# A change to a kernel

A Trainium2 kernel in raw Bass. Each change is traced through the code before it is run; then its result is given, and at the end why.

## The inputs

The reference program's inputs, by name, type and shape:

~~~text
L0_attn_x: float32 [16, 512, 128]
L0_attn_Wq: float32 [128, 128]
L0_attn_bq: float32 [128]
L0_attn_Wk: float32 [128, 128]
L0_attn_bk: float32 [128]
L0_attn_Wv: float32 [128, 128]
L0_attn_bv: float32 [128]
L0_attn_Wo: float32 [128, 128]
L0_attn_bo: float32 [128]
L0_attn_phase: float32 [16, 3]
L0_attn_threshold: float32 []
L0_attn_temperature: float32 []
L0_ffn_weight: float32 [128, 128]
L0_ffn_bias: float32 [128]
~~~

## The kernel

This version passes the check below. Parts that the changes do not touch are left out, as marked.

~~~python
import math
from contextlib import ExitStack
import numpy as np
import concourse.bass as bass
from concourse import mybir
ALU = mybir.AluOpType
ACT = mybir.ActivationFunctionType
AX = mybir.AxisListType
F32 = mybir.dt.float32
BF16 = mybir.dt.bfloat16
F8 = mybir.dt.float8e4
NH, HD = 16, 8
B, L, H = 16, 512, 128
T = L // 128
NBLK = 4
BLK = H // NBLK
FUNCS = 6
NQ, QB = 4, 4
# ... lines 19 to 24 stand in the diff
QK_ROWS = TERMS * PART_ROWS
ALL_ROWS = QK_ROWS + 2
# ... lines 27 to 32 left out
LC = L // CH
# ... lines 34 to 53 left out
FIRST = dict(stats_ve=(0, 2, 4, 8), centre_ve=9, lnexp_act=10, rstd_ve=12, reduce_ve=14, scales_ve=16,
             to_grid_ve=17, from_grid_ve=19, turn_pe=(22, 24, 28, 32), xd_copy_act=(22, 24, 28, 32),
# ... lines 56 to 86 stand in the diff
    with ExitStack() as ctx:
        def sb(name, shape, dt):
            return ctx.enter_context(nc.sbuf_tensor(name, shape, dt))
        def ps(name, shape):
            return ctx.enter_context(nc.psum_tensor(name, shape, F32))
# ... lines 92 to 94 left out
        VX = sb("VX", [128, 2, QB, T, NH, HD + 1], F32)
        PART = sb("PART", [128, 8192], BF16)
        XC = sb("XC", [128, QB, T, H], F32)
        Q8 = [sb(f"Q8{f}", [128, QB, T, H], F8) for f in range(2)]
        XDT = [sb(f"XDT{f}", [128, L], F32) for f in range(2)]
        OTS = sb("OTS", [128, L], F32)
        WDT, WQ, WK, WV, WO = (sb(n, [128, H], F32) for n in ("WDT", "WQ", "WK", "WV", "WO"))
# ... lines 102 to 130 left out
        def big(at, size):
            return BIG[:, at:at + size]
        E = big(0, 16384).rearrange("p (s j k l) -> p s j k l", s=2, j=QB, k=T)
        LNM = big(16384, 4096).rearrange("p (s k l) -> p s k l", s=2, k=T)
        AT = big(20480, 4096).rearrange("p (s j t n) -> p s j t n", s=2, j=QB, t=T)
        X = [X0[:, :, :, :], big(24576, 2048).rearrange("p (j t n) -> p j t n", j=QB, t=T),
# ... lines 137 to 142 stand in the diff
        QF = PART[:, 1024:2048].bitcast(F32)
        KF = PART[:, 2048:3072].bitcast(F32)
        QPN = PART[:, 3072:6144].rearrange("p (a s l) -> p a s l", a=3, s=2)
        KP = PART[:, 6144:7680].rearrange("p (a l) -> p a l", a=3)
        XNTS = [XNT, OTS[:, :]]
# ... lines 148 to 150 left out
        KM = [PART[:, 0:4096].rearrange("p (h l) -> p h l", l=L),
              X3[:, :, :, :].rearrange("p j t n -> p (j t n)").bitcast(BF16).rearrange("p (h l) -> p h l", l=L)]
# ... lines 153 to 162 left out
        room = big(20480, 4096)
# ... lines 164 to 169 left out
        POS = room[:, 46 * LC:47 * LC]
        TRIG_D = nc.dram_tensor("trig_parts", [2, 3, FUNCS, NH, L], BF16).ap()
# ... lines 172 to 177 stand in the diff
        P_PS = ps("P_PS", [128, L])
        R_PS = ps("R_PS", [128, L])
        F_PS = ps("F_PS", [128, L])
        s = {}
        for n in """angles_in consts_in zero_set zeros_out ones_set con_set o_zero ident_made vx_ones
                w_grid w_turned bias_halved
                trig_v trig_args sines trig_q trig_k trig_out_q trig_out_k temp_ready val_ready sigmoids ln_mask
                xa_biased xn_ready xn_turned xnt_ready q_psum k_psum v_psum q_f k_f q_sq k_sq
# ... lines 186 to 191 stand in the diff
            s[n] = ctx.enter_context(nc.semaphore(n))
# ... lines 193 to 198 left out
        def past(count):
            return count > 0
# ... lines 201 to 210 left out
        def head_of(m):
            return HEAD_ORDER[m % NH]
# ... lines 213 to 218 left out
        def lnm_stored(engine, h):
            g = OUT_GROUP[h]
            engine.wait_ge(s[f"lnm_out_{g}"], 16 * GROUP_SIZE[g])
        def is_short(n):
            return n < NQ
        def x_of(n):
# ... lines 225 to 230 stand in the diff
        def calls_before(n, k):
            return sum(calls_of(i, k) for i in range(n))
        def epilogue_bank(n, j):
            return (F_PS, P_PS)[j % 2] if is_short(n) and n == NQ - 1 else F_PS
        def epilogue_turned(n, j):
            return XDT[1 - j % 2] if is_short(n) and n == NQ - 1 else XDT[1]
# ... lines 237 to 271 left out
        def load_stack(engine, m):
            n, h, slot = m // NH, head_of(m), m % 2
            if m >= 2:
                engine.wait_ge(s["s_ready"], STEPS * (m - 1))
# ... lines 276 to 296 left out
        def _(sp):
            def const(dst, src, slow=False, name="consts_in"):
                sp.dma_start(dst, src, allow_slow_non_contiguous=slow).then_inc(s[name], 16)
            def load_x(n):
                if not is_short(n):
                    sp.wait_ge(s["out_sent"], 16 * QB * n)
# ... lines 303 to 318 left out
            def store_mask(h):
                g = OUT_GROUP[h]
                sp.wait_ge(s["ln_mask"], MASK_ORDER.index(h) + 1)
                sp.dma_start(LNM_D[h], stage(h)).then_inc(s[f"lnm_out_{g}"], 16)
            def store_shift(n, j):
                g, ns = n * QB + j, 1 if j == QB - 1 else 2
                sp.wait_ge(s["bound_copied"], g - QB + 2)
                sp.dma_start(SHIFT_D[slot_of(n), j % 2, j:j + ns, :, :].rearrange("s h (t l) -> (h t) s l", t=T),
                             CB[:, 0:ns, :]).then_inc(s["bound_out"], 16)
            def load_mask(m):
                slot, h = m % 2, head_of(m)
                if is_short(m // NH):
                    sp.wait_ge(s["seeded"], T * (m - 1))
                    if m < NH:
# ... lines 333 to 338 stand in the diff
                sp.dma_start(out.rearrange("b (p t) h -> b p t h", t=T)[i * QB + j], x_of(n)[:, j, :, :])\
                  .then_inc(s["out_sent"], 16)
            def head(m):
                q, i = m // NH, m % NH
# ... lines 343 to 348 stand in the diff
                    load_stack(sp, m + 1)
# ... lines 350 to 355 left out
                if m == 3:
                    lnm_stored(sp, 15)
# ... lines 358 to 368 left out
            def general(n):
# ... lines 370 to 375 left out
                for i in range(NH):
                    m, u, slot = n * NH + i, (n - NQ) * NH + i, i % 2
                    sp.wait_ge(s["s_ready"], STEPS * (m - 1))
                    sp.wait_ge(s["seeded"], T * NQ * NH + STEPS * max(u - 1, 0))
# ... lines 380 to 426 left out
            sp.wait_ge(s["out_sent"], 16 * B)
# ... lines 428 to 435 left out
            with sp.If(sp.value_load(FLAG[0:1, 0:1], min_val=0, max_val=1) > 0):
                sp.wait_ge(s["out_sent"], 16 * 2 * B)
        @block.gpsimd
        def _(pool):
# ... lines 440 to 445 left out
            def add_bias(Y, bias, name):
                pool.tensor_tensor(Y, Y, bias[:, None, :].to_broadcast((128, T, H)), ALU.add).then_inc(s[name], 1)
# ... lines 448 to 511 left out
            pool.wait_ge(s["bound_copied"], 1)
# ... lines 513 to 516 left out
            pool.memset(VX[:, 1, :, :, :, HD:HD + 1], 1.0).then_inc(s["vx_ones"], 1)
# ... lines 518 to 543 left out
        def _(act):
# ... lines 545 to 557 left out
            def xd_copy0(n, j):
                act.wait_ge(s["xd_turned0"], n * QB + j + 1)
                if n in (2, 3):
                    act.wait_ge(s["ffn_psum0"], n * QB + j)
                    if j == 0:
                        act.wait_ge(s["y_psum"], QB * (n - 2))
# ... lines 564 to 586 left out
            def bound_exp(n, j):
                g = n * QB + j
                c = g - QB + 1
                act.wait_ge(s["bound_sq"], (c + 1) * 3)
# ... lines 591 to 593 left out
            def first_bound_exp():
                act.wait_ge(s["bound_sq"], 3)
# ... lines 596 to 598 left out
            def bound_copy(n, j):
# ... lines 600 to 604 left out
                ins.then_inc(s["bound_copied"], 1)
            def exp_step(m, k):
                act.wait_ge(s["s_ready"], STEPS * m + k + 1)
                j, pair = k // 2, k % 2
                if k == 0 and m < 2:
                    lnm_stored(act, (4, 9)[m])
                if j == 0 and m >= 2:
                    act.wait_ge(s["pv_done"], T * (m - 2) + 2 * pair + 2)
                act.activation(E[:, m % 2, j, 2 * pair:2 * pair + 2, :], S_PS[:, pair, :, :], ACT.Exp, scale=LOG_WEIGHT)\
# ... lines 614 to 627 stand in the diff
                    else:
                        act.wait_ge(s["norms_q"], QB * NQ)
                elif past(g):
                    act.wait_ge(s["y_psum"], g)
                if j < 2 and is_short(n) and n >= 1:
                    act.wait_ge(s["ffn_psum1"], n * QB)
                copy(epilogue_turned(n, j)[:, :], epilogue_bank(n, j)[:, :], "at_copied")
            def xd_copy1(n, j):
                g = n * QB + j
                act.wait_ge(s["xd_turned1"], g + 1)
                act.wait_ge(s["y_psum"], (n + 1) * QB)
# ... lines 639 to 656 left out
            def attention(q):
                for tick in range(TICKS):
# ... lines 659 to 669 left out
                    for j, c in enumerate(CHAINS[q]):
# ... lines 671 to 676 left out
                        if tick == c + SECOND[q]["sqrt_act"]:
                            bound_exp(q + 1, j)
                        if tick == c + SECOND[q]["bound_act"]:
                            bound_copy(q + 1, j)
                    if q < len(LATE):
                        for e, at in enumerate(LATE[q]):
                            if tick == at["lnexp_act"]:
                                lnexp(q + 2, 0, e)
                            if tick in at["xd_copy_act"]:
                                xd_copy0(q + 2, 2 * e + at["xd_copy_act"].index(tick))
# ... lines 687 to 694 stand in the diff
                            xd_copy1(q - 1, LAST[q]["xd_copy_act"].index(tick))
            def max_copy(n, h):
# ... lines 697 to 764 left out
        def _(ve):
            TT = ve.tensor_tensor
            ve.memset(OTS[:, :], 0.0).then_inc(s["zero_set"], 1)
# ... lines 768 to 864 left out
            def rstd(n, k, e):
# ... lines 866 to 870 left out
                n_(TT(a, r, r, ALU.mult))
                n_(ve.scalar_tensor_tensor(out=a, in0=a, scalar=-0.5, in1=v, op0=ALU.mult, op1=ALU.mult))
                n_(ve.scalar_tensor_tensor(out=r2, in0=a, scalar=1.5, in1=r, op0=ALU.add, op1=ALU.mult))
            def batches_of(n, f, e):
                w = QB // calls_of(n, 2 * f)
                return slice(e * w, (e + 1) * w)
            def tiles_of(n, f, e):
                w = QT_ // calls_of(n, 2 * f)
                return slice(e * w, (e + 1) * w)
# ... lines 880 to 892 stand in the diff
            def rows_of(n, f, e):
                return (centred(n, f, e).rearrange("p j t (b k) -> p (j t b) k", k=BLK),
                        Q8[f][:, batches_of(n, f, e)].rearrange("p j t (b k) -> p (j t b) k", k=BLK))
            def block_tops(n, f, e=0):
                c = quants(n, f, e, 1)
                top = SC[:, f, 0, tiles_of(n, f, e), :].rearrange("p t b -> p (t b)")
                c(ve.tensor_reduce(top, rows_of(n, f, e)[0], AX.X, ALU.max, apply_absolute_value=True))
            def block_scales(n, f, e=0):
# ... lines 901 to 905 left out
                c(ve.reciprocal(inv, scale), wait=False)
# ... lines 907 to 912 left out
            def to_grid(n, f, e=0):
                settle(ve)
                rows, grid = rows_of(n, f, e)
                TT(grid, rows, scale_of(n, f, e, 2), ALU.mult, saturate=False).then_inc(s[f"quant{f}"], 1)
            def from_grid(n, f, e=0):
# ... lines 918 to 920 left out
                TT(rows, grid, scale_of(n, f, e, 3), ALU.mult).then_inc(s[f"quant{f}"], 1)
            def add_ffn(n, f, j):
# ... lines 923 to 927 left out
                TT(xj, bank[:, :].rearrange("p (t n) -> p t n", t=T), xj, ALU.add).then_inc(s[f"ffn_added{f}"], 1)
            def stats1(n, j):
                ve.wait_ge(s["ffn_added0"], n * QB + j + 1)
# ... lines 931 to 962 left out
            def v_part(n, j):
# ... lines 964 to 968 left out
                ve.wait_ge(s["vx_ones"], 2 if is_short(n) and n > 0 else 1)
# ... lines 970 to 973 left out
            def k_top(n, j):
                g = n * QB + j
                ve.wait_ge(s["norms_k"], g + 1)
# ... lines 977 to 979 left out
            def bound_sq(n, j):
# ... lines 981 to 1018 left out
            def first_bounds_copy():
# ... lines 1020 to 1027 left out
                ve.sem_inc(s["bound_copied"], 1)
            def seed(m, pair):
                slot = m % 2
                if m > 0:
                    ve.wait_ge(s["e_ready"], STEPS * m - 1 + pair)
                if m >= 2:
                    ve.wait_ge(s[f"lnm_in{slot}"], 16 * (m // 2))
                else:
                    ve.wait_ge(s["ln_mask"], MASK_ORDER.index(head_of(m)) + 1)
                    ve.wait_ge(s["sigmoids"], 2 * HALF_TILES)
# ... lines 1038 to 1058 stand in the diff
                ve.wait_ge(s["xa_bo"], g + 1)
                xj = x_of(n)[:, j, :, :]
                TT(xj, epilogue_bank(n, j)[:, :].rearrange("p (t n) -> p t n", t=T), xj, ALU.add)\
                    .then_inc(s["x_after"], 1)
            def stats2(n, j):
                ve.wait_ge(s["x_after"], n * QB + j + 1)
                stats(n, 2, j)
            def attention(q):
# ... lines 1067 to 1073 stand in the diff
                        seed(m + 1, k - STEPS + 2)
            def background(q, tick):
                if q == 0:
                    if tick in FIRST["stats_ve"]:
                        stats0(1, FIRST["stats_ve"].index(tick))
                    if tick == FIRST["centre_ve"]:
                        centre(1, 0)
                    if tick == FIRST["rstd_ve"]:
                        rstd(1, 0, 0)
                    if tick == FIRST["reduce_ve"]:
# ... lines 1084 to 1120 left out
                if q < len(LATE):
                    for e, at in enumerate(LATE[q]):
# ... lines 1123 to 1133 left out
                        if tick == at["to_grid_ve"]:
                            to_grid(n, 0, e)
                        if tick == at["from_grid_ve"]:
                            from_grid(n, 0, e)
                        if tick in at["add_ve"]:
                            j = 2 * e + at["add_ve"].index(tick)
                            add_ffn(n, 0, j)
                        if tick in at["stats1_ve"]:
                            stats1(n, 2 * e + at["stats1_ve"].index(tick))
                        if tick == at["rstd1_ve"]:
# ... lines 1144 to 1149 stand in the diff
                        stats2(n, LAST[q]["stats_ve"].index(tick))
                    if tick == LAST[q]["centre_ve"]:
                        centre(n, 1)
                    if tick == LAST[q]["rstd_ve"]:
                        rstd(n, 2, 0)
                    if tick == LAST[q]["reduce_ve"]:
                        block_tops(n, 1)
                    if tick == LAST[q]["scales_ve"]:
                        block_scales(n, 1)
                    if tick == LAST[q]["to_grid_ve"]:
# ... lines 1160 to 1195 left out
            def row_maxima(n, h):
                u = (n - NQ) * NH + h
                for c in range(QB):
                    ve.wait_ge(s["max_scores"], u * QB + c + 1)
                    ve.tensor_reduce(MX[:, c, :], S_PS[:, :, :, :].rearrange("p a b l -> p (a b) l"),
                                     AX.X, ALU.max).then_inc(s["max_found"], 1)
# ... lines 1202 to 1206 left out
            def general(n):
# ... lines 1208 to 1219 left out
                for h in range(NH):
# ... lines 1221 to 1223 left out
                    for k in range(STEPS):
                        if k >= 2:
                            ve.wait_ge(s["e_ready"], STEPS * m + k - 1)
# ... lines 1227 to 1251 left out
            def first_square(j, q):
# ... lines 1253 to 1257 left out
                TT(SQR[:, i, :], F_, F_, ALU.mult).then_inc(s[f"{q}_sq"], 1)
# ... lines 1259 to 1303 left out
            ve.tensor_reduce(FLAGF[:, :], R_PS[0:1, 0:128], AX.X, ALU.max).then_inc(s["flag_found"], 1)
# ... lines 1305 to 1309 left out
        def _(pe):
            pe.wait_ge(s["ident_made"], 4)
            pe.wait_ge(s["w_grid"], 14)
            pe.transpose(P_PS[:, 0:H], XC[:, 1, 1, :], IDENT[:, :]).then_inc(s["w_turned"], 1)
            def turn(dst, src, name):
                for t in range(T):
                    mm = pe.transpose(dst[:, 128 * t:128 * t + 128], src[:, t, :], IDENT[:, :])
                mm.then_inc(s[name], 1)
            def rows_product(dst, lhsT, rhs, name):
                for t in range(T):
                    mm = pe.matmul(dst[:, 128 * t:128 * t + 128], lhsT[:, 128 * t:128 * t + 128], rhs[:, :],
                                   start=True, stop=True)
                mm.then_inc(s[name], 1)
            def turn_xd0(n, j):
                pe.wait_ge(s["quant0"], (calls_before(n, 0) + j * calls_of(n, 0) // QB + 1) * K_QUANT)
                if n in (2, 3):
                    pe.wait_ge(s["ffn_added0"], n * QB + j)
                    if j == 0:
                        pe.wait_ge(s["x_after"], QB * (n - 2))
                    if j == 2:
                        pe.wait_ge(s["ffn_added1"], QB * (n - 2))
                elif j >= 2:
                    pe.wait_ge(s["ffn_added0"], n * QB + j - 1)
                elif past(n):
                    pe.wait_ge(s["v_ready"], QB * n)
                    if not is_short(n):
                        pe.wait_ge(s["ffn_added1"], QB * n)
# ... lines 1337 to 1340 left out
            def turn_xn(n, j):
                g = n * QB + j
                pe.wait_ge(s["xn_ready"], (g + 1) * T)
                pe.wait_ge(s["ffn_added0"], (n + 1) * QB)
# ... lines 1345 to 1347 left out
                elif past(g):
                    pe.wait_ge(s["v_ready"], g)
                turn(chain_bank(n, j), XC[:, j, :, :], "xn_turned")
# ... lines 1351 to 1355 left out
                pe.matmul(chain_bank(n, j)[:, :], WK[:, :], XNTS[j % 2] if n == 0 else XNT, start=True, stop=True).then_inc(s["k_psum"], 1)
# ... lines 1357 to 1368 stand in the diff
                else:
                    pe.wait_ge(s["bound_copied"], g - QB + 1)
                pe.matmul((O_PS if n == 0 else R_PS)[0:NH, :], HSEL[:, :], SQR[:, 1, :], start=True, stop=True)\
                  .then_inc(s["norms_k"], 1)
            def norms_q(n, j):
                at = 80 * j if n == 0 else 0
                pe.wait_ge(s["k_top"], 2 * (n * QB + j) + 2)
                for t in range(T):
                    pe.matmul(R_PS[:, at + NH * t:at + NH * t + NH], SQR[:, 0, 128 * t:128 * t + 128], HSEL[:, :],
# ... lines 1378 to 1389 stand in the diff
                pe.wait_ge(s["bound_row"], 3)
# ... lines 1391 to 1393 left out
            def scores(m, k):
# ... lines 1395 to 1398 left out
                if j:
                    pe.wait_ge(s["e_ready"], STEPS * m + k - 1)
# ... lines 1401 to 1407 left out
            def weighted(m, kb):
                n, h = m // NH, head_of(m)
                if kb == 0:
# ... lines 1411 to 1413 left out
                    if past(m):
                        pe.wait_ge(s["o_copied"], m)
                pe.wait_ge(s["e_ready"], STEPS * m + STEPS - 1 + kb // 2)
                for j in range(QB):
                    mm = pe.matmul(O_PS[32 * j:32 * j + HD + 1, :], VX[:, slot_of(n), j, kb, h, :],
                                   E[:, m % 2, j, kb, :], start=kb == 0, stop=kb == T - 1)
# ... lines 1420 to 1434 stand in the diff
                        pe.wait_ge(s["ffn_added1"], QB * n)
# ... lines 1436 to 1451 stand in the diff
                pe.wait_ge(s["x_after"], (n + 1) * QB)
                if j == 0 and n + 3 < NQ:
                    pe.wait_ge(s["ffn_added0"], (n + 3) * QB + 2)
                if is_short(n) and n == NQ - 1:
                    if j >= 2:
# ... lines 1457 to 1469 stand in the diff
                    if tick in FIRST["ffn_pe"]:
                        ffn0(1, FIRST["ffn_pe"].index(tick))
                for j, c in enumerate(CHAINS[q]):
                    n = q + 1
                    if tick == c + SECOND[q]["turn_pe"]:
                        turn_xn(n, j)
                    if tick == c + SECOND[q]["q_pe"]:
                        project_q(n, j)
                    if tick == c + SECOND[q]["k_pe"]:
                        project_k(n, j)
# ... lines 1480 to 1490 stand in the diff
                            turn_xd0(q + 2, 2 * e + at["turn_pe"].index(tick))
                        if tick in at["ffn_pe"]:
# ... lines 1493 to 1500 stand in the diff
                        turn_xd1(n, LAST[q]["turn_xd_pe"].index(tick))
                    if tick in LAST[q]["ffn_pe"]:
                        ffn1(n, LAST[q]["ffn_pe"].index(tick))
            def attention(q):
                for tick in range(TICKS):
                    h, k = tick // STEPS, tick % STEPS
# ... lines 1507 to 1518 stand in the diff
                        weighted(m - 1, k // 2)
# ... lines 1520 to 1523 left out
            def max_scores(n, h):
                slot, u, m = h % 2, (n - NQ) * NH + h, n * NH + h
                stack_ready(u, slot)
                pe.wait_ge(s["e_ready"], STEPS * m)
                for c in range(QB):
                    if c:
                        pe.wait_ge(s["max_found"], u * QB + c)
                    for qb in range(T):
                        mm = pe.matmul(S_PS[:, qb // 2, qb % 2, :], QT[0:QK_ROWS, slot, c, 128 * qb:128 * qb + 128],
# ... lines 1533 to 1539 stand in the diff
            def general(n):
                for j in range(QB):
# ... lines 1542 to 1548 left out
                for h in range(NH):
# ... lines 1550 to 1552 left out
                    for k in range(STEPS):
                        c, pair = k // 2, k % 2
                        pe.wait_ge(s["seeded"], T * NQ * NH + STEPS * u + k + 1)
# ... lines 1556 to 1583 left out
            for t in range(HALF_TILES):
# ... lines 1585 to 1587 left out
                what, *js = steps.get(t, (None,))
                for j in js:
                    what(0, j)
            pe.wait_ge(s["trig_in1"], 96)
            val(HALF_TILES)
            val(HALF_TILES + 1)
            if COPIES > 1:
# ... lines 1595 to 1601 stand in the diff
                     (0, norms_q, 2), (0, project_q, 3), (0, project_k, 3), (0, project_v, 3)]
            t = HALF_TILES + 2
            for tiles, what, j in steps:
# ... lines 1605 to 1615 stand in the diff
                attention(q)
            last = NQ * NH - 1
# ... lines 1618 to 1621 left out
            for j in range(0, QB, 2):
                for f in (turn_at, out_product):
                    f(NQ - 1, j)
                    f(NQ - 1, j + 1)
            for j in range(0, QB, 2):
                for f in (turn_xd1, ffn1):
# ... lines 1628 to 1634 stand in the diff
_INS = ["L0_attn_x", "L0_attn_Wq", "L0_attn_bq", "L0_attn_Wk", "L0_attn_bk", "L0_attn_Wv", "L0_attn_bv",
        "L0_attn_Wo", "L0_attn_bo", "L0_attn_phase", "L0_attn_threshold", "L0_attn_temperature",
# ... lines 1637 to 1645 left out
        args.append(nc.dram_tensor(name, a.shape, _mybir.dt.from_np(a.dtype), kind="ExternalInput").ap())
# ... lines 1647 to 1656 left out
~~~

## The check

Each version is built for the chip and then run in the instruction-level simulator with its race detector on. The run must end, and the outputs must be finite and agree with the reference within bounds. A version can fail by a data race, a semaphore race, a deadlock, NaN or inf, wrong values, a read of memory that it has not written, or a refusal by the build. The simulator fills memory that was never written with NaN and refuses most reads of bytes that still belong to an earlier tile.

## Change 1, to the kernel above

~~~diff
--- before.py
+++ after.py
@@ -19,6 +19,8 @@
 QT_ = QB * T
 STEPS = 2 * QB
 TICKS = NH * STEPS
+BY_DRAM = NQ - 1
+FIRST_TURNED = NH * BY_DRAM
 GROUPS = ((0, 3), (3, 5), (5, 6))
 TERMS = len(GROUPS) * 2
 PART_ROWS = 2 * HD
@@ -56,31 +58,32 @@
              ffn_pe=(24, 27, 31, 35), add_ve=(25, 28, 32, 36), stats1_ve=(27, 29, 33, 37), lnexp1_act=(31, 39),
              rstd1_ve=(33, 41), norm_ve=(41, 57, 73, 89))
 LATE = ((dict(stats_ve=(50, 52), lnexp_act=54, rstd_ve=60, centre_ve=64, reduce_ve=66, scales_ve=68, to_grid_ve=72,
-              from_grid_ve=74, turn_pe=(82, 90), xd_copy_act=(82, 90), ffn_pe=(84, 92), add_ve=(85, 93),
+              from_grid_ve=74, turn_pe=(81, 89), xd_copy_act=(81, 89), ffn_pe=(84, 92), add_ve=(85, 93),
               stats1_ve=(88, 96), lnexp1_act=98, rstd1_ve=99),
          dict(stats_ve=(82, 83), lnexp_act=87, rstd_ve=91, centre_ve=97, reduce_ve=98, scales_ve=101, to_grid_ve=104,
-              from_grid_ve=106, turn_pe=(110, 118), xd_copy_act=(110, 118), ffn_pe=(112, 120), add_ve=(113, 121),
-              stats1_ve=(114, 122), lnexp1_act=124, rstd1_ve=125)),
-        (dict(stats_ve=(26, 28), lnexp_act=30, rstd_ve=32, centre_ve=33, reduce_ve=34, scales_ve=36, to_grid_ve=41,
-              from_grid_ve=44, turn_pe=(50, 58), xd_copy_act=(50, 58), ffn_pe=(52, 60), add_ve=(53, 61),
-              stats1_ve=(57, 66), lnexp1_act=69, rstd1_ve=73),
-         dict(stats_ve=(76, 81), lnexp_act=83, rstd_ve=84, centre_ve=90, reduce_ve=91, scales_ve=92, to_grid_ve=97,
-              from_grid_ve=98, turn_pe=(110, 118), xd_copy_act=(110, 118), ffn_pe=(112, 120), add_ve=(113, 121),
-              stats1_ve=(114, 122), lnexp1_act=124, rstd1_ve=125)))
-CHAINS = ((43, 59, 75, 91), (3, 27, 51, 75), (3, 27, 51, 75), ())
-APART = dict(norm_ve=-2, turn_pe=0, xnt_act=1, q_pe=5, q_act=5, hi_q_ve=6, mid_q_ve=9, k_pe=13, k_act=13, hi_k_ve=14,
+              from_grid_ve=106, turn_pe=(113, 121), xd_copy_act=(113, 121), ffn_pe=(114, 122), add_ve=(115, 123),
+              stats1_ve=(116, 124), lnexp1_act=125, rstd1_ve=126)),
+        (dict(stats_ve=(26, 28), lnexp_act=30, rstd_ve=32, centre_ve=33, reduce_ve=41, scales_ve=42, to_grid_ve=49,
+              from_grid_ve=50, turn_pe=(65, 73), xd_copy_act=(65, 73), ffn_pe=(66, 74), add_ve=(67, 75),
+              stats1_ve=(76, 80), lnexp1_act=81, rstd1_ve=83),
+         dict(stats_ve=(84, 85), lnexp_act=87, rstd_ve=88, centre_ve=90, reduce_ve=92, scales_ve=93, to_grid_ve=97,
+              from_grid_ve=98, turn_pe=(113, 121), xd_copy_act=(113, 121), ffn_pe=(114, 122), add_ve=(115, 123),
+              stats1_ve=(116, 124), lnexp1_act=125, rstd1_ve=126)))
+CHAINS = ((43, 59, 75, 91), (11, 35, 59, 83), (11, 35, 59, 83), ())
+APART = dict(norm_ve=-7, turn_pe=-2, xnt_act=-2, q_pe=5, q_act=5, hi_q_ve=6, mid_q_ve=9, k_pe=13, k_act=13, hi_k_ve=14,
              mid_k_ve=18, norms_k_pe=17, k_top_ve=17, norms_q_pe=19, sq_ve=19, sqrt_act=20, v_pe=21, v_ve=22,
              row_ve=23, turn_bound_pe=25, bound_act=26)
 CLOSE = APART | dict(k_pe=9, k_act=9, hi_k_ve=10, mid_k_ve=14, v_pe=13, v_ve=14)
 SECOND = (CLOSE, APART, APART, {})
-AMID = dict(turn_pe=(10, 18, 26, 34), at_act=(10, 18, 26, 34), out_pe=(12, 20, 28, 36), add_ve=(13, 21, 29, 37),
-            stats_ve=(16, 24, 32, 40), lnexp_act=42, centre_ve=49, rstd_ve=50, reduce_ve=56, scales_ve=58,
-            to_grid_ve=64, from_grid_ve=72, turn_xd_pe=(75, 82, 90, 98), xd_copy_act=(75, 82, 90, 98),
-            ffn_pe=(77, 84, 92, 100), add_ffn_ve=(77, 85, 93, 101))
-ALONE = dict(turn_pe=(14, 22, 30, 38), at_act=(14, 22, 30, 38), out_pe=(16, 24, 32, 40), add_ve=(17, 25, 33, 41),
-             stats_ve=(18, 26, 34, 42), lnexp_act=44, centre_ve=48, rstd_ve=49, reduce_ve=50, scales_ve=53,
-             to_grid_ve=56, from_grid_ve=58, turn_xd_pe=(62, 70, 78, 86), xd_copy_act=(62, 70, 78, 86),
-             ffn_pe=(64, 72, 80, 88), add_ffn_ve=(65, 73, 81, 89))
+SUMS_HEAD = 2
+AMID = dict(invert_ve=20, normalize_ve=(36, 38, 44, 46), out_pe=(42, 44, 50, 52), add_ve=(43, 45, 51, 53),
+            stats_ve=(44, 48, 52, 56), lnexp_act=58, centre_ve=59, rstd_ve=60, reduce_ve=64, scales_ve=66,
+            to_grid_ve=67, from_grid_ve=72, turn_xd_pe=(82, 89, 97, 105), xd_copy_act=(82, 89, 97, 105),
+            ffn_pe=(84, 90, 98, 106), add_ffn_ve=(85, 91, 99, 107))
+ALONE = dict(invert_ve=20, normalize_ve=(36, 38, 40, 42), out_pe=(40, 42, 48, 50), add_ve=(41, 43, 49, 51),
+             stats_ve=(42, 44, 50, 52), lnexp_act=54, centre_ve=56, rstd_ve=57, reduce_ve=58, scales_ve=61,
+             to_grid_ve=64, from_grid_ve=66, turn_xd_pe=(73, 81, 89, 97), xd_copy_act=(73, 81, 89, 97),
+             ffn_pe=(74, 82, 90, 98), add_ffn_ve=(75, 83, 91, 99))
 LAST = ({}, AMID, AMID, ALONE)
 def macaron_kernel(nc, x, Wq, bq, Wk, bk, Wv, bv, Wo, bo, phase, threshold, temperature,
                    w_ffn, b_ffn, pos, out):
@@ -137,6 +140,8 @@
              big(26624, 2048).rearrange("p (j t n) -> p j t n", j=QB, t=T), X3[:, :, :, :]]
         KT = big(28672, 2048).bitcast(BF16).rearrange("p (s c l) -> p s c l", s=2, c=4)
         QT = big(30720, 2048).bitcast(BF16).rearrange("p (s c l) -> p s c l", s=2, c=4)
+        ROWS, INV = (big(20480 + 2048 * i, 2048).rearrange("p (j l) -> p j l", j=QB) for i in range(2))
+        SUMS = big(22528, 2 * QB * NH * L // 128).rearrange("p (i x) -> p i x", i=2)
         def stage(h):
             return big(2048 * STAGE[h], 2048)
         XNT = PART[:, 0:1024].bitcast(F32)
@@ -172,6 +177,8 @@
         LNM_D = nc.dram_tensor("ln_masks", [NH, 128, T * L], F32).ap()
         Q_D = nc.dram_tensor("q_parts", [2, 128, 3, 2, QB, L], BF16).ap()
         K_D = nc.dram_tensor("k_parts", [2, 128, 3, 2, K_COLS, L], BF16).ap()
+        O_D = nc.dram_tensor("head_rows", [2, NH, 128 // QB, QB, L], F32).ap()
+        INV_D = nc.dram_tensor("inverse_sums", [NH, QB, L], F32).ap()
         SHIFT_D = nc.dram_tensor("shift_rows", [2, 2, QB, NH, L], BF16).ap()
         S_PS = ps("S_PS", [128, 2, 2, L])
         O_PS = ps("O_PS", [128, L])
@@ -186,6 +193,7 @@
                 q_hi k_hi q_r1 k_r1 q_mid k_mid q_lo k_lo q_neg first_out_q first_out_k first_out_shift first_stack parts_out_q parts_out_k v_ready
                 guard_set norms_k k_top norms_q bound_sq bound_exp bound_row bound_turned bound_copied cb_set bound_out
                 seeded s_ready e_ready pv_done o_copied o_turned o_rd o_normed
+                o_out sums_in inverted inverse_out rows_in inverse_in at_ready
                 at_turned at_copied y_psum xa_bo x_after xb_biased out_sent
                 top_turned flag_found flag_ready rows_zeroed
                 max_scores max_found max_parts max_turned max_row max_in""".split():
@@ -225,6 +233,10 @@
             return X[n] if is_short(n) else X[0]
         def slot_of(n):
             return n % 2 if is_short(n) else 0
+        def at_of(n):
+            return X[0] if n == BY_DRAM else AT[:, 0]
+        def centred_of(n):
+            return AT[:, 1] if n < BY_DRAM else at_of(n)
         def calls_of(n, k):
             halved = {0: range(2, NQ), 1: range(2 * NQ), 2: range(NQ - 1, NQ)}
             return 2 if n in halved[k] else 1
@@ -333,6 +345,35 @@
                         lnm_stored(sp, h)
                         lnm_stored(sp, HEAD_ORDER[slot])
                 sp.dma_start(LNM[:, slot, :, :].rearrange("p k l -> p (k l)"), LNM_D[h]).then_inc(s[f"lnm_in{slot}"], 16)
+            def store_o(m):
+                n, h = m // NH, head_of(m)
+                sp.wait_ge(s["o_copied"], m + 1)
+                if n >= 2:
+                    sp.wait_ge(s["rows_in"], 16 * (n - 1))
+                sp.dma_start(O_D[n % 2, h].rearrange("r j l -> j r l"), OTS[:, :]).then_inc(s["o_out"], 16)
+            def load_sums(n):
+                sp.wait_ge(s["o_out"], 16 * NH * (n + 1))
+                if past(n):
+                    sp.wait_ge(s["xd_turned1"], QB * n)
+                    sp.wait_ge(s["y_psum"], QB * n)
+                else:
+                    lnm_stored(sp, 13)
+                sp.dma_start(SUMS[:, 0, :],
+                             O_D[n % 2, :, HD].rearrange("h j (q x) -> h (j q) x", x=SUMS.shape[2]))\
+                  .then_inc(s["sums_in"], 16)
+                sp.dma_start(ROWS.rearrange("p j l -> p (j l)"),
+                             O_D[n % 2, :, 0:HD].rearrange("h d j l -> h d (j l)")).then_inc(s["rows_in"], 16)
+            def store_inverses(n):
+                sp.wait_ge(s["inverted"], n + 1)
+                if past(n):
+                    sp.wait_ge(s["inverse_in"], 16 * n)
+                sp.dma_start(INV_D.rearrange("h j (q x) -> (h j q) x", x=SUMS.shape[2]), SUMS[:, 1, :])\
+                  .then_inc(s["inverse_out"], 16)
+            def load_inverses(n):
+                sp.wait_ge(s["inverse_out"], 16 * (n + 1))
+                sp.dma_start(INV.rearrange("p j l -> p (j l)"),
+                             INV_D.rearrange("h j l -> h (j l)")[:, None, :].to_broadcast((NH, HD, QB * L)))\
+                  .then_inc(s["inverse_in"], 16)
             def store(n, j):
                 i = n if is_short(n) else n - NQ
                 sp.wait_ge(s["ffn_added1"], n * QB + j + 1)
@@ -343,6 +384,16 @@
                 more = m + 1 < NQ * NH
                 if more and m >= 1:
                     load_mask(m + 1)
+                if 2 <= m < FIRST_TURNED + 2:
+                    store_o(m - 2)
+                if q > 0:
+                    if i == SUMS_HEAD:
+                        load_sums(q - 1)
+                    if i == SUMS_HEAD + 1:
+                        store_inverses(q - 1)
+                    if i == SUMS_HEAD + 2:
+                        load_inverses(q - 1)
+                if more and m >= 1:
                     if m == 1:
                         for h in range(13, 15):
                             store_mask(h)
@@ -614,14 +665,16 @@
                    .then_inc(s["e_ready"], 1)
             def o_copy(m):
                 act.wait_ge(s["pv_done"], T * (m + 1))
-                if past(m):
-                    act.wait_ge(s["o_turned"], m)
+                if m > FIRST_TURNED:
+                    act.wait_ge(s["o_turned"], m - FIRST_TURNED)
+                elif past(m):
+                    act.wait_ge(s["o_out"], 16 * m)
                 else:
                     act.wait_ge(s["first_out_shift"], 16)
                 act.activation(OTS[:, :], O_PS[:, :], ACT.Identity, bias=CON[:, 2:3]).then_inc(s["o_copied"], 1)
             def at_copy(n, j):
                 g = n * QB + j
-                act.wait_ge(s["at_turned"], g + 1)
+                act.wait_ge(s["at_turned"], g - QB * BY_DRAM + 1)
                 if is_short(n) and n == NQ - 1:
                     if j >= 2:
                         act.wait_ge(s["y_psum"], g - 1)
@@ -687,8 +740,6 @@
                             if tick == at["lnexp1_act"]:
                                 lnexp(q + 2, 1, e)
                     if q > 0:
-                        if tick in LAST[q]["at_act"]:
-                            at_copy(q - 1, LAST[q]["at_act"].index(tick))
                         if tick == LAST[q]["lnexp_act"]:
                             lnexp(q - 1, 2, 0)
                         if tick in LAST[q]["xd_copy_act"]:
@@ -880,13 +931,15 @@
             def quants(n, f, e, k):
                 return Count(ve, f"quant{f}", (calls_before(n, 2 * f) + e) * K_QUANT + k)
             def centred(n, f, e):
-                return (XC if f == 0 else AT[:, slot_of(n)])[:, batches_of(n, f, e)]
+                return (XC if f == 0 else centred_of(n))[:, batches_of(n, f, e)]
             def centre(n, f, e=0):
                 c, js, ts = quants(n, f, e, 0), batches_of(n, f, e), tiles_of(n, f, e)
                 if f == 0 and past(n):
                     ve.wait_ge(s["xn_turned"], QB * (n - 1) + js.stop)
-                if f == 1:
-                    ve.wait_ge(s["at_turned"], QB * n + js.stop)
+                if f == 1 and n < BY_DRAM:
+                    ve.wait_ge(s["at_ready"], QB * (n + 1))
+                elif f == 1:
+                    ve.wait_ge(s["at_turned"], QB * (n - BY_DRAM) + js.stop)
                 rows = "p j t n -> p (j t) n"
                 c(TT(centred(n, f, e).rearrange(rows), x_of(n)[:, js].rearrange(rows),
                      MV[:, 2 * f, ts, 0:1].to_broadcast((128, ts.stop - ts.start, H)), ALU.subtract))
@@ -1038,21 +1091,26 @@
                 for i in range(2):
                     ve.tensor_copy(S_PS[:, pair, i, :], LNM[:, slot, 2 * pair + i, :]).then_inc(s["seeded"], 1)
             def o_norm(m):
-                n, h = m // NH, head_of(m)
-                ve.wait_ge(s["o_turned"], m + 1)
+                n, h, i = m // NH, head_of(m), m - FIRST_TURNED
+                ve.wait_ge(s["o_turned"], i + 1)
                 if m % NH == 0:
                     if not is_short(n):
                         ve.wait_ge(s["xd_turned1"], QB * n)
-                    elif n >= 2:
-                        ve.wait_ge(s["xd_turned1"], QB * (n - 1))
-                    elif n == 0:
-                        lnm_stored(ve, 13)
+                    else:
+                        ve.wait_ge(s["out_sent"], 16 * QB)
                 turned = R_PS[:, :].rearrange("p (t g r) -> p t g r", t=T, g=QB)
                 ve.reciprocal(RD[:, :, :], turned[:, :, :, HD]).then_inc(s["o_rd"], 1)
-                ve.wait_ge(s["o_rd"], m + 1)
-                TT(AT[:, slot_of(n), :, :, HD * h:HD * h + HD].rearrange("p j t d -> p t j d"),
+                ve.wait_ge(s["o_rd"], i + 1)
+                TT(at_of(n)[:, :, :, HD * h:HD * h + HD].rearrange("p j t d -> p t j d"),
                    turned[:, :, :, 0:HD], RD[:, :, :, None].to_broadcast((128, T, QB, HD)), ALU.mult)\
                     .then_inc(s["o_normed"], 1)
+            def invert(n):
+                ve.wait_ge(s["sums_in"], 16 * (n + 1))
+                ve.reciprocal(SUMS[:, 1, :], SUMS[:, 0, :]).then_inc(s["inverted"], 1)
+            def normalize(n, j):
+                ve.wait_ge(s["rows_in"], 16 * (n + 1))
+                ve.wait_ge(s["inverse_in"], 16 * (n + 1))
+                TT(ROWS[:, j, :], ROWS[:, j, :], INV[:, j, :], ALU.mult).then_inc(s["at_ready"], 1)
             def add_attention(n, j):
                 g = n * QB + j
                 ve.wait_ge(s["y_psum"], g + 1)
@@ -1067,7 +1125,7 @@
                 for tick in range(TICKS):
                     k = tick % STEPS
                     m = q * NH + tick // STEPS
-                    if k == 1 and m >= 2:
+                    if k == 1 and m >= FIRST_TURNED + 2:
                         o_norm(m - 2)
                     background(q, tick)
                     if k >= STEPS - 2 and m + 1 < NQ * NH:
@@ -1144,6 +1202,10 @@
                             rstd(n, 1, e)
                 if q > 0:
                     n = q - 1
+                    if tick == LAST[q]["invert_ve"]:
+                        invert(n)
+                    if tick in LAST[q]["normalize_ve"]:
+                        normalize(n, LAST[q]["normalize_ve"].index(tick))
                     if tick in LAST[q]["add_ve"]:
                         add_attention(n, LAST[q]["add_ve"].index(tick))
                     if tick in LAST[q]["stats_ve"]:
@@ -1357,12 +1419,10 @@
             def project_v(n, j):
                 pe.wait_ge(s["k_f"], n * QB + j + 1)
                 rows_product(chain_bank(n, j), XNTS[j % 2] if n == 0 else XNT, WV, "v_psum")
-            def norms_k(n, j, normed):
+            def norms_k(n, j):
                 g = n * QB + j
                 pe.wait_ge(s["q_sq"], g + 1)
                 pe.wait_ge(s["k_sq"], g + 1)
-                if past(normed):
-                    pe.wait_ge(s["o_normed"], normed)
                 if n == 0:
                     pe.wait_ge(s["o_zero"], 1)
                     pe.wait_ge(s["k_top"], 2 * j)
@@ -1378,12 +1438,10 @@
                               start=True, stop=True)
                 pe.matmul(R_PS[:, at + 64:at + 64 + NH], ONES[:, :], KDIAG[:, :], start=True, stop=True)\
                   .then_inc(s["norms_q"], 1)
-            def turn_bound(n, j, normed):
+            def turn_bound(n, j):
                 g = n * QB + j
                 pe.wait_ge(s["bound_row"], 3 * (g - QB + 2))
                 pe.wait_ge(s["bound_copied"], g - QB + 1)
-                if past(normed):
-                    pe.wait_ge(s["o_normed"], normed)
                 pe.matmul(R_PS[0:NH * T, 0:128], BROW[:, :, :].rearrange("p h t -> p (h t)"), IDB[:, :],
                           start=True, stop=True).then_inc(s["bound_turned"], 1)
             def turn_first_bounds():
@@ -1420,15 +1478,17 @@
                 mm.then_inc(s["pv_done"], 1)
             def turn_o(m):
                 pe.wait_ge(s["o_copied"], m + 1)
-                if past(m):
-                    pe.wait_ge(s["o_normed"], m)
+                if m == FIRST_TURNED:
+                    pe.wait_ge(s["bound_copied"], 1 + QB * (NQ - 1))
+                else:
+                    pe.wait_ge(s["o_normed"], m - FIRST_TURNED)
                 for t in range(T):
                     mm = pe.transpose(R_PS[:, 128 * t:128 * t + 128], OTS[:, 128 * t:128 * t + 128], IDENT[:, :])
                 mm.then_inc(s["o_turned"], 1)
             def turn_at(n, j):
                 g = n * QB + j
-                pe.wait_ge(s["o_normed"], (n + 1) * NH)
-                if is_short(n) and n == NQ - 1:
+                pe.wait_ge(s["o_normed"], (n + 1) * NH - FIRST_TURNED)
+                if is_short(n):
                     if j >= 2:
                         pe.wait_ge(s["x_after"], g - 1)
                     else:
@@ -1436,16 +1496,23 @@
                 elif j:
                     pe.wait_ge(s["x_after"], g)
                 else:
-                    if past(n):
-                        pe.wait_ge(s["ffn_added1"], QB * n)
-                    if is_short(n):
+                    pe.wait_ge(s["ffn_added1"], QB * n)
+                    pe.wait_ge(s["ffn_added0"], QB * (n + 1))
+                turn(epilogue_bank(n, j), at_of(n)[:, j, :, :], "at_turned")
+            def out_product(n, j):
+                g = n * QB + j
+                if n < BY_DRAM:
+                    pe.wait_ge(s["at_ready"], g + 1)
+                    if j:
+                        pe.wait_ge(s["x_after"], g)
+                    else:
+                        if past(n):
+                            pe.wait_ge(s["ffn_added1"], QB * n)
                         pe.wait_ge(s["ffn_added0"], QB * min(n + 3, NQ))
-                    else:
-                        pe.wait_ge(s["ffn_added0"], QB * (n + 1))
-                turn(epilogue_bank(n, j), AT[:, slot_of(n), j, :, :], "at_turned")
-            def out_product(n, j):
-                pe.wait_ge(s["at_copied"], n * QB + j + 1)
-                rows_product(epilogue_bank(n, j), epilogue_turned(n, j), WO, "y_psum")
+                    rows_product(epilogue_bank(n, j), ROWS[:, j, :], WO, "y_psum")
+                else:
+                    pe.wait_ge(s["at_copied"], g - QB * BY_DRAM + 1)
+                    rows_product(epilogue_bank(n, j), epilogue_turned(n, j), WO, "y_psum")
             def turn_xd1(n, j):
                 g = n * QB + j
                 pe.wait_ge(s["quant1"], (calls_before(n, 2) + j * calls_of(n, 2) // QB + 1) * K_QUANT)
@@ -1457,13 +1524,11 @@
                         pe.wait_ge(s["ffn_added1"], g - 1)
                 elif j:
                     pe.wait_ge(s["ffn_added1"], g)
-                turn(epilogue_bank(n, j), AT[:, slot_of(n), j, :, :], "xd_turned1")
+                turn(epilogue_bank(n, j), centred_of(n)[:, j, :, :], "xd_turned1")
             def ffn1(n, j):
                 pe.wait_ge(s["xd_copied1"], n * QB + j + 1)
                 rows_product(epilogue_bank(n, j), epilogue_turned(n, j), WDT, "ffn_psum1")
             def background(q, tick):
-                m, k = q * NH + tick // STEPS, tick % STEPS
-                normed = max(m - 2 + (k > 1), 0)
                 if q == 0:
                     if tick in FIRST["turn_pe"]:
                         turn_xd0(1, FIRST["turn_pe"].index(tick))
@@ -1480,11 +1545,11 @@
                     if tick == c + SECOND[q]["v_pe"]:
                         project_v(n, j)
                     if tick == c + SECOND[q]["norms_k_pe"]:
-                        norms_k(n, j, normed)
+                        norms_k(n, j)
                     if tick == c + SECOND[q]["norms_q_pe"]:
                         norms_q(n, j)
                     if tick == c + SECOND[q]["turn_bound_pe"]:
-                        turn_bound(n, j, normed)
+                        turn_bound(n, j)
                 if q < len(LATE):
                     for e, at in enumerate(LATE[q]):
                         if tick in at["turn_pe"]:
@@ -1493,8 +1558,6 @@
                             ffn0(q + 2, 2 * e + at["ffn_pe"].index(tick))
                 if q > 0:
                     n = q - 1
-                    if tick in LAST[q]["turn_pe"]:
-                        turn_at(n, LAST[q]["turn_pe"].index(tick))
                     if tick in LAST[q]["out_pe"]:
                         out_product(n, LAST[q]["out_pe"].index(tick))
                     if tick in LAST[q]["turn_xd_pe"]:
@@ -1507,12 +1570,7 @@
                     m = q * NH + h
                     if k < 2:
                         background(q, tick)
-                    if k == 1 and m >= 2:
-                        c = CHAINS[q]
-                        done = len([a for a in c if a + SECOND[q]["norms_q_pe"] <= tick])
-                        turned = len([a for a in c if a + SECOND[q]["turn_bound_pe"] <= tick])
-                        pe.wait_ge(s["bound_sq"], 3 * (1 + QB * q + done))
-                        pe.wait_ge(s["bound_copied"], 1 + QB * q + turned)
+                    if k == 1 and m >= FIRST_TURNED + 2:
                         turn_o(m - 2)
                     scores(m, k)
                     if k % 2 and m >= 1:
@@ -1533,7 +1591,7 @@
                                        KT[0:QK_ROWS, slot, K_COL[c], :], start=True, stop=True)
                     mm.then_inc(s["max_scores"], 1)
                 pe.wait_ge(s["max_parts"], (u + 1) * 3)
-                pe.wait_ge(s["o_normed"], m)
+                pe.wait_ge(s["o_normed"], m - FIRST_TURNED)
                 pe.transpose(R_PS[0:32, :].bitcast(BF16)[:, 0:128],
                              MXB[:, :, :, :].rearrange("p j h t -> p (j h t)"), IDB[:, :])\
                   .then_inc(s["max_turned"], 1)
@@ -1595,7 +1653,7 @@
                 pe.wait_ge(s["trig_more1"], 96 * (COPIES - 1))
             for what, j in ((turn_xn, 0), (project_q, 0), (turn_xn, 1), (project_k, 0), (project_v, 0), (project_q, 1)):
                 what(0, j)
-            norms_k(0, 0, 0)
+            norms_k(0, 0)
             norms_q(0, 0)
             steps = [(2, turn_xn, 2), (2, project_k, 1), (2, project_v, 1), (2, norms_k, 1), (0, norms_q, 1),
                      (2, project_q, 2), (1, turn_xn, 3), (1, project_k, 2), (1, project_v, 2), (1, norms_k, 2),
@@ -1605,11 +1663,8 @@
                 for _ in range(tiles):
                     val(t)
                     t = t + 1
-                if what is norms_k:
-                    norms_k(0, j, 0)
-                else:
-                    what(0, j)
-            norms_k(0, 3, 0)
+                what(0, j)
+            norms_k(0, 3)
             norms_q(0, 3)
             turn_first_bounds()
             for q in range(NQ):
@@ -1628,7 +1683,7 @@
                     f(NQ - 1, j)
                     f(NQ - 1, j + 1)
             pe.wait_ge(s["bound_row"], 3 * (B - QB + 1))
-            pe.wait_ge(s["o_normed"], NH * NQ)
+            pe.wait_ge(s["o_normed"], NH)
             pe.matmul(R_PS[0:1, 0:128], BMAX[:, 0:1], IDENT[:, :], start=True, stop=True)\
               .then_inc(s["top_turned"], 1)
             general_path(pe, general)
~~~

### Trace

1. The diff in order.
- Constants: BY_DRAM=3, FIRST_TURNED=48.
- Schedules: LATE, CHAINS, APART, AMID and ALONE are retimed.
- Buffers: ROWS = BIG 20480..22528, INV = 22528..24576, SUMS = 22528..23040. DRAM gains O_D and INV_D.
- Semaphores: o_out, sums_in, inverted, inverse_out, rows_in, inverse_in, at_ready.
- Helpers: `at_of`, `centred_of`.
- SP: store_o, load_sums, store_inverses, load_inverses, called in `head`.
- ACT: o_copy and at_copy counts; at_copy leaves `attention`.
- VE: centre, o_norm, invert, normalize.
- PE: norms_k and turn_bound lose `normed`; turn_o, turn_at, out_product and turn_xd1 change; the waits before turn_o go; general and tail counts are rebased.

2. Layout. OTS row 32j+r goes to `O_D[n % 2, h].rearrange("r j l -> j r l")`, so r=0..7 are head columns and r=8 is the sum. SUMS has 2·4·16·512/128 = 512 columns, x=256; partition 8h+2j+q matches both `h (j q) x` and `(h j q) x`. ROWS partition 8h+d matches the H row that the old transpose gave, and lhsT column 128t+p is the same position. INV repeats each head's row over 8 partitions. All 128 rows of each new SBUF tile are written. Values agree.

3. Does SUMS inside INV get clobbered? invert reads SUMS[:,0] and writes SUMS[:,1]; the store waits `inverted`; load_inverses waits inverse_out 16(n+1). Both halves are dead when INV lands. Closed by `sp.wait_ge(s["inverse_out"], 16 * (n + 1))`.

4. OTS reuse. o_copy(1) waits o_out 16, o_copy(47) waits 752, o_copy(48) waits 768, o_copy(49) waits o_turned 1. In head 18, SP issues store_o(16) and then load_sums(0) waits o_out 256. Could store 16 supply part of 256? store_o(16) waits o_copied 17, and o_copy(16) waited o_out 256 first. In q=2, store 32 is held behind 512 likewise. In q=3 head 50 issues no store, and 768 is the full total. Closed.

5. O_D slot reuse. store_o(32) waits rows_in 16. The sum row's read is covered because SP already waited `inverted` 1, and invert waited sums_in 16. INV_D reuse has `inverse_in` 16n. Closed.

6. ROWS and INV reuse. load_sums(1) waits xd_turned1 4 and y_psum 4, so both the centred tile AT[:,1] and the ROWS products have been read. The centre of n<3 writes AT[:,1] after at_ready 4(n+1). For n=0, SP has passed every short mask's lnm_stored check through its own load_mask calls and adds head 13. Startup uses of this room precede those masks. No collision appears.

7. Does VE blocking on DRAM form a cycle? invert sits at tick 20, head 18, k=4. SP needs seeded 72 (seed 17 ends in head 16), then o_copied 17, whose PV ran in head 17. normalize at tick 36 is head 20, k=4; load_inverses(0) is in SP head 20 after o_copied 19. PE's first product is tick 42. The exact o_copy slot is left out, but turn_o at k=1 of head m+2 depended on it before. No printed cycle.

8. Tighter ticks. In q=1, turn_xn(2,1) is at 35-2=33 and waits v_ready 9, from v_part(2,0) at 11+22=33. LATE centre(3,0) is also at 33 and needs xn_turned 10, that same turn. Is centre ahead of v_part on VE? The VE chain calls are left out; the LATE block is printed after that gap, and on PE and ACT the chain loop precedes LATE. Nothing printed puts centre first. In q=0, turn 57 and v_part 57 face only earlier work, and centre at 64 needs count 6, reached at 57. Second halves: centre 97 after turn 89, centre 90 after turn 81. No shown deadlock.

9. F_PS. In q=1 products run at 42,44,50,52 and adds at 43,45,51,53; turn_xd0(3,0) at 65 waits x_after 4. turn_xd1(0,0) at 82 needs ffn_added0 14, from adds at 67 and 75. turn_xd0(3,2) at 113 needs ffn_added1 4, reached at 107. In q=3, normalize 36..42 precedes products 40..50. Closed.

10. R_PS with the o_normed waits removed. No turn_o runs before m=48, issued in head 50 of q=3, where CHAINS is empty. turn_o(48) waits bound_copied 13, all short bounds. m=49 waits o_normed 1; the tail waits 16; general subtracts 48. Closed by `pe.wait_ge(s["bound_copied"], 1 + QB * (NQ - 1))`.

11. The new target of o_norm for n=3 is X[0]. The last readers of X[0] are the four store(0,j) DMAs, each adding 16 to out_sent. VE waits `ve.wait_ge(s["out_sent"], 16 * QB)`, that is 64, in head 50. By then store(1,0..3) may also be issued: each waits only `ffn_added1` 5..8, reached by VE in q=2 before this wait. The same semaphore can thus climb to 128. Is store(1,0) held behind completion of store(0,3)? store shows no out_sent wait, and none of load_sums, load_inverses or store_o waits out_sent. load_x does so only for general samples.

12. Does SP issue order close it? The Trainium skill, "DMA: Bandwidth & Descriptors", says two DMAs through one queue are not ordered in completion, and that a shared semaphore can reach a lower threshold through a later DMA's increments. Here 64 might be made of parts of store(0,3) missing and parts of store(1,0) present. The wait might then not identify the first four stores, and the write to X[0] relies on it. Many microseconds separate the groups, so values probably stay right; the ordering is still not established. Other partial counts are kept apart: lnm_out has a semaphore per group with full totals, lnm_in one per slot, and the general out_sent waits name all stores issued. The SP lines around the store calls are left out and might hold a wait, but none is printed.

13. Weighing. DRAM routing, buffer overlap and counts close. The tick 33 order is unshown but likely sound. The remaining fault is likely the ambiguous wait on out_sent 64 with eight stores perhaps able to meet it, a semaphore race first and an X[0] race behind it. It is possible rather than certain that the detector objects. The forecast is a semaphore race, with moderate confidence.

Verdict before the run: it fails with a semaphore race (chance of passing: 46 in 100).

### Result

The version passed the check. It also gave the right result on a Trainium2 chip.

## Why change 1 passed

A near version deadlocked:

~~~text
DeadlockException: Deadlock detected!
simulate(): machine quiescent with 21 timeline(s) still parked — deadlock:
  core 0 I-14667: parked on SemWait { wait: SyncWait { sync_type: semaphore, id: 180, ant_name: Some("x_after"), wait_mode: sem_ge_imm, wait_value: Some(4), wait_reg: None }, receive_overhead_ns: 29 }
  core 0 I-2439: parked on SemWait { wait: SyncWait { sync_type: semaphore, id: 139, ant_name: Some("k_mid"), wait_mode: sem_ge_imm, wait_value: Some(10), wait_reg: None }, receive_overhead_ns: 35 }
[cut]
~~~

From that version to this one (the hunks that bear on the fault; one other is left out):

~~~diff
--- before.py
+++ after.py
@@ -59,17 +59,17 @@
              rstd1_ve=(33, 41), norm_ve=(41, 57, 73, 89))
 LATE = ((dict(stats_ve=(50, 52), lnexp_act=54, rstd_ve=60, centre_ve=64, reduce_ve=66, scales_ve=68, to_grid_ve=72,
-              from_grid_ve=74, turn_pe=(82, 90), xd_copy_act=(82, 90), ffn_pe=(84, 92), add_ve=(85, 93),
+              from_grid_ve=74, turn_pe=(81, 89), xd_copy_act=(81, 89), ffn_pe=(84, 92), add_ve=(85, 93),
               stats1_ve=(88, 96), lnexp1_act=98, rstd1_ve=99),
          dict(stats_ve=(82, 83), lnexp_act=87, rstd_ve=91, centre_ve=97, reduce_ve=98, scales_ve=101, to_grid_ve=104,
-              from_grid_ve=106, turn_pe=(110, 118), xd_copy_act=(110, 118), ffn_pe=(112, 120), add_ve=(113, 121),
-              stats1_ve=(114, 122), lnexp1_act=124, rstd1_ve=125)),
-        (dict(stats_ve=(26, 28), lnexp_act=30, rstd_ve=32, centre_ve=33, reduce_ve=34, scales_ve=36, to_grid_ve=41,
-              from_grid_ve=44, turn_pe=(50, 58), xd_copy_act=(50, 58), ffn_pe=(52, 60), add_ve=(53, 61),
-              stats1_ve=(57, 66), lnexp1_act=69, rstd1_ve=73),
-         dict(stats_ve=(76, 81), lnexp_act=83, rstd_ve=84, centre_ve=90, reduce_ve=91, scales_ve=92, to_grid_ve=97,
-              from_grid_ve=98, turn_pe=(110, 118), xd_copy_act=(110, 118), ffn_pe=(112, 120), add_ve=(113, 121),
-              stats1_ve=(114, 122), lnexp1_act=124, rstd1_ve=125)))
+              from_grid_ve=106, turn_pe=(113, 121), xd_copy_act=(113, 121), ffn_pe=(114, 122), add_ve=(115, 123),
+              stats1_ve=(116, 124), lnexp1_act=125, rstd1_ve=126)),
+        (dict(stats_ve=(26, 28), lnexp_act=30, rstd_ve=32, centre_ve=33, reduce_ve=41, scales_ve=42, to_grid_ve=49,
+              from_grid_ve=50, turn_pe=(65, 73), xd_copy_act=(65, 73), ffn_pe=(66, 74), add_ve=(67, 75),
+              stats1_ve=(76, 80), lnexp1_act=81, rstd1_ve=83),
+         dict(stats_ve=(84, 85), lnexp_act=87, rstd_ve=88, centre_ve=90, reduce_ve=92, scales_ve=93, to_grid_ve=97,
+              from_grid_ve=98, turn_pe=(113, 121), xd_copy_act=(113, 121), ffn_pe=(114, 122), add_ve=(115, 123),
+              stats1_ve=(116, 124), lnexp1_act=125, rstd1_ve=126)))
 CHAINS = ((43, 59, 75, 91), (11, 35, 59, 83), (11, 35, 59, 83), ())
-APART = dict(norm_ve=-7, turn_pe=-2, xnt_act=-1, q_pe=5, q_act=5, hi_q_ve=6, mid_q_ve=9, k_pe=13, k_act=13, hi_k_ve=14,
+APART = dict(norm_ve=-7, turn_pe=-2, xnt_act=-2, q_pe=5, q_act=5, hi_q_ve=6, mid_q_ve=9, k_pe=13, k_act=13, hi_k_ve=14,
              mid_k_ve=18, norms_k_pe=17, k_top_ve=17, norms_q_pe=19, sq_ve=19, sqrt_act=20, v_pe=21, v_ve=22,
              row_ve=23, turn_bound_pe=25, bound_act=26)
~~~

The decisive place is sample 3's early feed-forward turn in `q = 1`, which shares F_PS with sample 0's attention products.

`turn_xd0(3, 0)` runs `pe.wait_ge(s["x_after"], QB * (n - 2))`, so it needs 4. The fourth increment comes from `add_attention(0, 3)`, which waits for `out_product(0, 3)` on the same PE stream. AMID puts the last two products at ticks 50 and 52 and the adds at 51 and 53.

The near version kept `turn_pe=(50, 58)` in the second LATE entry. In PE's `background`, the LATE block precedes the `q > 0` block, so PE stopped at tick 50 on `x_after` 4 with both products still behind it. That is the message's parked wait. The `k_mid` 10 wait is likely downstream: VE would stop at the tick 51 add, ahead of `mid_k_ve` at 35 + 18 = 53.

`turn_pe=(65, 73)` places the wait after tick 52. The kernel before the change used (50, 58) safely, because its products ended at 36 and its adds at 37. The deciding rule comes from the code: an in-order stream must issue the producer before it waits for that producer's result.

The trace in hindsight. Steps 11 and 12 went wrong, and step 13 repeated their conclusion as the remaining fault and the forecast. They took `ve.wait_ge(s["out_sent"], 16 * QB)` as the only order before X[0] is overwritten. The hazard of a shared semaphore is real as the DMA page states it, and that stores only read X[0] does not remove it; here VE's full waits on later masks, passed on to SP by `seeded` before store(1,0), show the first four stores complete, so 64 cannot be such a mix. The same page says that when a later descriptor of one queue on one engine completes, an earlier one has finished reading.

VE also waits on later SP DMAs: `ve.wait_ge(s[f"lnm_in{slot}"], 16 * (m // 2))` for each seed, and `inverse_in` 32 in `normalize(1, j)`. These are full totals. The mask and store patterns span 128 partitions, so all 16 engines take part. Provided sample 0's stores are issued well before head 50, which the left-out calls would fix, their reads have ended. The pass shows only that the checker accepted the wait.

Step 9 stated the decisive margin, tick 65 against products ending at 52, but closed it without noting that PE runs its LATE block first. The counts in step 8 hold.

To carry over. When a retimed schedule moves producers later, compare each same-stream wait's tick with the last producer's tick, including the order of blocks inside one tick. Before saying that a shared DMA count leaves its data open to a race, check whether full waits on later DMAs of that queue, which use all the earlier ones' engines, already prove the earlier reads ended.
